# A change to a kernel

A Trainium2 kernel in raw Bass. Each change is traced through the code before it is run; then its result is given, and at the end why.

## The inputs

From the reference program:

~~~python
kernel_name = 'mk_seq_postln_d1_jaxref_r8_e4ae38'
~~~

The reference program's inputs, by name, type and shape:

~~~text
L0_attn_hidden_states: float32 [1, 1024, 512]
L0_attn_w_in: float32 [1284, 512]
L0_attn_conv_w: float32 [768, 4]
L0_attn_conv_b: float32 [768]
L0_attn_A_log: float32 [4]
L0_attn_D: float32 [4]
L0_attn_dt_bias: float32 [4]
L0_attn_w_out: float32 [512, 512]
L0_attn_ln1_w: float32 [512]
L0_attn_ln2_w: float32 [512]
L0_attn_gate_w: float32 [1792, 512]
L0_attn_up_w: float32 [1792, 512]
L0_attn_down_w: float32 [512, 1792]
L0_ffn_W_gate: float32 [1376, 512]
L0_ffn_W_up: float32 [1376, 512]
L0_ffn_W_down: float32 [512, 1376]
~~~

## The kernel

This version passes the check below. Parts that the changes do not touch are left out, as marked.

~~~python
from contextlib import ExitStack
import numpy as np
import concourse.bass as bass
from concourse import mybir
F32 = mybir.dt.float32
F32R = mybir.dt.float32r
ALU = mybir.AluOpType
ACT = mybir.ActivationFunctionType
P = 128
L = 1024
DM = 512
KT = DM // P
H = 4
NCH = L // P
NHALF = 2
CPH = NCH // NHALF
HT = L // NHALF
TAPS = 4
HALO = TAPS - 1
CONV = 6
EPS = 1e-5
NEVER = -1e30
F_MLP, F_FFN = 1792, 1376
T_MLP = F_MLP // P
T_FFN = -(-F_FFN // P)
IN_TILES = [("dt", 0), ("conv", 1), ("conv", 0), ("conv", 2), ("conv", 3), ("conv", 4),
            ("conv", 5), ("z", 0), ("z", 1), ("z", 2), ("z", 3), ("pad", 0)]
IN_PAIRS = len(IN_TILES) // 2
STAGES = [(IN_PAIRS, H, T_MLP, 0), (IN_PAIRS, H, T_MLP, 1),
          (IN_PAIRS + T_MLP, H + T_MLP, T_FFN, 0), (IN_PAIRS + T_MLP, H + T_MLP, T_FFN, 1)]
BASE = [0, T_MLP, 2 * T_MLP, 2 * T_MLP + T_FFN]
STEPS = 2 * (T_MLP + T_FFN)
U0 = NHALF * IN_PAIRS
CONSTS = 5
SOFT_STEPS = 24
BETWEEN = {(-1, 2): (0,), (0, 0): (1,), (0, 1): (2,), (1, 0): (3,), (1, 1): (4,), (1, 2): (5,),
           (2, 0): (6,), (2, 1): (7,), (2, 2): (8,), (3, 1): (9,), (3, 2): (10,)}
CONV_ORDER = [j for kind, j in IN_TILES if kind == "conv"]
IN_COUNT = len(IN_TILES) - 1
ATANH = [1.0 / (2 * n + 1) for n in range(8)]
def build(nc, x, pairs, downs, conv_w, conv_b, a_log, d_skip, dt_bias, ln1, ln2, out):
    ctx = ExitStack()
    with ctx:
        def sb(name, shape, dt=F32):
            return ctx.enter_context(nc.sbuf_tensor(name, shape, dt))
        def sem(name):
            return ctx.enter_context(nc.semaphore(name))
        resid = sb("resid", [P, NCH, DM])
        act_hi = sb("act_hi", [P, NHALF, KT, HT], F32R)
        act_lo = sb("act_lo", [P, NHALF, KT, HT], F32R)
        zs = sb("zs", [P, NHALF, H, HT])
        cin = sb("cin", [P, CONV, HALO + HT])
        xbc = sb("xbc", [P, NHALF, CONV, HT])
        wo_hi = sb("wo_hi", [P, H, DM], F32R)
        wo_lo = sb("wo_lo", [P, H, DM], F32R)
        pair_raw = sb("pair_raw", [P, 2, 2, KT, P])
        pair_hi = sb("pair_hi", [P, 2, 2, KT, P], F32R)
# ... lines 58 to 102 left out
        rstd = sb("rstd", [P, CPH])
        shift = sb("shift", [P, CPH])
# ... lines 105 to 108 left out
        bank = [ctx.enter_context(nc.psum_tensor(f"bank{i}", [P, DM], F32)) for i in range(8)]
        B_IN = bank[0:2]
        B_S, B_D, B_E, B_Y, B_ST, B_O = bank[2:8]
        B_ACC = bank[2:6]
        B_BX = bank[1]
        B_NT = [bank[6], bank[7]]
        def in_bank(half, i):
            return B_IN[0 if half else i % 2]
        def x_bank(c):
            return [B_E, B_O, B_Y, B_ST][c] if c < CPH else [B_E, B_O][c % 2]
        def heads(b):
            return b[:, :].rearrange("p (h q) -> p h q", h=H)
# ... lines 121 to 126 left out
        phi, plo, pair_used, dhi, dlo, down_used = map(
            sem, ("pair_hi_rdy", "pair_lo_rdy", "pair_used", "down_hi_rdy", "down_lo_rdy", "down_used"))
# ... lines 129 to 132 left out
        cin_rdy, halo_rdy, tap_dve, conv_rdy, car_pre = map(
            sem, ("cin_rdy", "halo_rdy", "tap_dve", "conv_rdy", "car_pre"))
        dtt_ps, dt_sum, soft, dt_exp = map(sem, ("dtt_ps", "dt_sum", "soft", "dt_exp"))
        bxt_ps, bx_rdy = sem("bxt_ps"), sem("bx_rdy")
        r_rdy, s_ps, d_ps, e_ps, dec_exp, car_exp, end_rdy = map(
            sem, ("r_rdy", "s_ps", "d_ps", "e_ps", "dec_exp", "car_exp", "end_rdy"))
        att_mul, att_d, ce_rdy, xs_rdy = map(sem, ("att_mul", "att_d", "ce_rdy", "xs_rdy"))
        y_ps, st_ps, st_rdy, y_rdy, y_hi_s, y_lo_s = map(
            sem, ("y_ps", "st_ps", "state_rdy", "y_rdy", "y_hi_rdy", "y_lo_rdy"))
        o_ps, hid_rdy, hx_rdy, h2_rdy, h2t_ps, h2t_hi, h2t_lo = map(
            sem, ("o_ps", "hid_rdy", "hx_rdy", "h2_rdy", "h2t_ps", "h2t_hi", "h2t_lo"))
        up_ps, gate_ps, silu_rdy, g_rdy, g_hi_s, g_lo_s = map(
            sem, ("up_ps", "gate_ps", "silu_rdy", "g_rdy", "g_hi_rdy", "g_lo_rdy"))
        acc_ps, acc_free, bn_rdy, mv_rdy, ve_rdy, rstd_rdy, ln_rdy, lt_ps, lt_hi, lt_lo = map(
            sem, ("acc_ps", "acc_free", "bn_rdy", "mv_rdy", "ve_rdy", "rstd_rdy", "ln_rdy", "lt_ps", "lt_hi", "lt_lo"))
        minus_mean, shift_rdy = sem("minus_mean"), sem("shift_rdy")
        out_done = sem("out_done")
        def per_head(t):
            return t.rearrange("p (a h) -> p a h", a=1).to_broadcast([P, CPH, H])
        def wait(eng, s, value):
            if not isinstance(value, int) or value > 0:
                eng.wait_ge(s, value)
        block = ctx.enter_context(nc.Block())
        @block.sync
        def _(sp):
            def load_pair(u, tile, slot):
                wait(sp, plo, u - 1)
                sp.dma_start(pair_raw[:, slot, :, :, :], pairs[tile]).then_inc(pair_in[slot], 16)
            def load_down(v, tile, slot):
                wait(sp, dlo, v - 1)
                sp.dma_start(down_raw[:, slot, :], downs[tile]).then_inc(down_in[slot], 16)
            for c in range(CPH):
                sp.dma_start(resid[:, c, :], x[c]).then_inc(x_in[c], 16)
                if c == 0:
                    sp.dma_start(ln_b[:, :], ln1.to_broadcast([P, DM])).then_inc(ln1_in, 16)
            load_pair(0, 0, 0)
            load_pair(1, 1, 1)
            for dst, src in ((cw[:, :, :], conv_w), (cb[:, :], conv_b),
                             (dtb_b[:, :], dt_bias.to_broadcast([P, H])),
                             (neg_a[:, :], a_log.to_broadcast([P, H])),
                             (dskip_b[:, :], d_skip.to_broadcast([P, H]))):
                sp.dma_start(dst, src).then_inc(consts_in, 16)
            for c in range(CPH, NCH):
                sp.dma_start(resid[:, c, :], x[c]).then_inc(x_in[c], 16)
            load_down(0, 0, 0)
            load_down(1, 1, 1)
            for u in range(2, U0 + 2):
                load_pair(u, u % IN_PAIRS if u < U0 else IN_PAIRS + u - U0, u % 2)
                if u == 9:
                    sp.wait_ge(xn_rdy, NCH)
                    sp.dma_start(ln_b[:, :], ln2.to_broadcast([P, DM])).then_inc(ln2_in, 16)
                if u == 6:
                    load_down(2, 2, 0)
                    load_down(3, 3, 1)
            load_down(H, H, 0)
            for s, (p0, d0, n, half) in enumerate(STAGES):
                b = BASE[s]
                looped = (n - 2) // 2
                with sp.Fori(0, looped) as i:
                    for j in range(2):
                        load_pair(i * 2 + (U0 + b + j + 2), i * 2 + (p0 + j + 2), (b + j) % 2)
                        load_down(i * 2 + (H + b + j + 1), i * 2 + (d0 + j + 1), (b + j + 1) % 2)
                for k in range(2 * looped, n):
                    g = b + k
                    following = STAGES[s + 1] if s + 1 < len(STAGES) else None
                    if k + 2 < n:
                        load_pair(U0 + g + 2, p0 + k + 2, g % 2)
                    elif following:
                        load_pair(U0 + g + 2, following[0] + k + 2 - n, g % 2)
                    if k + 1 < n:
                        load_down(H + g + 1, d0 + k + 1, (g + 1) % 2)
                    elif following:
                        load_down(H + g + 1, following[1], (g + 1) % 2)
            for half in range(NHALF):
                for t in range(CPH):
                    wait(sp, ln_rdy, (NHALF + half) * CPH + t + 1)
                    sp.dma_start(out[half * CPH + t], resid[:, half * CPH + t, :]).then_inc(out_done, 16)
            sp.wait_ge(out_done, 16 * NCH)
        @block.gpsimd
        def _(pool):
            pool.memset(ident[:, :], 0.0).then_inc(zeroed, 1)
            pool.memset(half_neg[:, :], -0.5).then_inc(zeroed, 1)
            pool.memset(minus_one[:, :], -1.0).then_inc(zeroed, 1)
            pool.wait_ge(zeroed, 3)
            pool.affine_select(out=ident[:, :], in_=ident[:, :], compare_op=ALU.not_equal, fill=1.0,
                               base=0, pattern=[[-1, P]], channel_multiplier=1).then_inc(masks, 1)
            pool.memset(strict_f[:, :], 0.0).then_inc(zeroed, 1)
# ... lines 220 to 230 left out
            def rms_of(which, n, squares, count):
                pool.wait_ge(squares, count)
                pool.tensor_scalar(rms[:, which, count - 1:count], ssq[:, which, count - 1:count],
                                   1.0 / DM, EPS, ALU.mult, ALU.add).then_inc(ms_rdy, 1)
                pool.wait_ge(ms_rdy, n + 1)
                pool.tensor_tensor(rms[:, which, count - 1:count], rms[:, which, count - 1:count],
                                   half_neg[:, :], ALU.pow).then_inc(rms_rdy, 1)
            for c in range(CPH):
                rms_of(0, c, xsq, c + 1)
            for j, (hi_signal, signal) in enumerate(((first_hi, first_lo), (phi, plo))):
                pool.wait_ge(hi_signal, 1)
                pool.tensor_tensor(pair_lo[:, 0, j, :, :], pair_raw[:, 0, j, :, :],
                                   pair_hi[:, 0, j, :, :].bitcast(F32), ALU.subtract).then_inc(signal, 1)
            pool.wait_ge(masks, 4)
            pool.wait_ge(consts_in, CONSTS * 16)
# ... lines 246 to 253 left out
                def step(instruction):
                    instruction.then_inc(soft, 1)
                    done[0] += 1
                    pool.wait_ge(soft, done[0])
# ... lines 258 to 278 left out
            def out_weight_lo(v):
                pool.wait_ge(dhi, v + 1)
                pool.tensor_tensor(wo_lo[:, v, :], down_raw[:, v % 2, :], wo_hi[:, v, :].bitcast(F32), ALU.subtract)\
                    .then_inc(dlo, 1)
            def tri_times_a(n):
                half, c = divmod(n, CPH)
                pool.wait_ge(soft, SOFT_STEPS * (half + 1))
                wait(pool, e_ps, n)
                pool.tensor_tensor(
                    r_hl[:, :, :, :].rearrange("p s h q -> p (s h) q"),
                    tri[:, :].rearrange("p (a q) -> p a q", a=1).to_broadcast([P, 2 * H, P]),
                    a_hl[:, half, c, :, :].bitcast(F32).rearrange("p s (h a) -> p (s h) a", a=1)
                        .to_broadcast([P, 2 * H, P]),
                    ALU.mult).then_inc(r_rdy, 1)
            def decays(n):
                half, c = divmod(n, CPH)
                pool.wait_ge(dec_exp, n + 1)
                wait(pool, xs_rdy, n - 1)
                pool.tensor_tensor(to_end[:, n % 2, :], decay[:, :, P - 1], dt_c[:, half, c, :], ALU.mult)\
                    .then_inc(end_rdy, 1)
                pool.wait_ge(car_exp, n + 1)
                wait(pool, y_ps, n)
                pool.tensor_tensor(ce[:, :, :], carry[:, :, :],
                                   xbc[:, half, 2:CONV, c * P:(c + 1) * P], ALU.mult).then_inc(ce_rdy, 1)
            softplus(0)
            tri_times_a(0)
# ... lines 305 to 317 left out
                    pool.wait_ge(hid_rdy, it)
                    pool.tensor_tensor(resid[:, it - 1, :], resid[:, it - 1, :], hid[:, :], ALU.add)\
                        .then_inc(hx_rdy, 1)
            for s in range(len(STAGES)):
                for t in range(CPH):
                    n = s * CPH + t
                    pool.wait_ge(mv_rdy, n + 1)
                    pool.tensor_scalar(rstd[:, t:t + 1], mv[:, t, 1:2], EPS, None, ALU.add)\
                        .then_inc(ve_rdy, 1)
                    if s == len(STAGES) - 1:
                        pool.tensor_scalar(shift[:, t:t + 1], mv[:, t, 0:1], -1.0, None, ALU.mult)\
                            .then_inc(minus_mean, 1)
                    pool.wait_ge(ve_rdy, n + 1)
                    pool.tensor_tensor(rstd[:, t:t + 1], rstd[:, t:t + 1], half_neg[:, :], ALU.pow)\
                        .then_inc(rstd_rdy, 1)
                    if s == len(STAGES) - 1:
                        pool.wait_ge(minus_mean, t + 1)
                        pool.wait_ge(rstd_rdy, n + 1)
                        pool.tensor_tensor(shift[:, t:t + 1], shift[:, t:t + 1], rstd[:, t:t + 1], ALU.mult)\
                            .then_inc(shift_rdy, 1)
        @block.tensor
        def _(pe):
            def three(dst, w_hi, w_lo, m_hi, m_lo, start, stop):
                pe.matmul(dst, w_hi, m_hi, start=start, stop=False)
                pe.matmul(dst, w_hi, m_lo, start=False, stop=False)
                return pe.matmul(dst, w_lo, m_hi, start=False, stop=stop)
            def transpose_chunk(dst, src, signal):
                for k in range(KT):
                    last = pe.transpose(dst[:, k * P:(k + 1) * P], src[:, k * P:(k + 1) * P], ident[:, :])
                last.then_inc(signal, 1)
            def x_t(c):
                pe.wait_ge(xn_rdy, c + 1)
                if c >= CPH:
                    wait(pe, xt_lo, c - 1 if c >= CPH + 2 else CPH)
                transpose_chunk(x_bank(c), normed[:, c % 2, :], xt_ps)
            def project(half, i):
                u, j = half * IN_PAIRS + i // 2, i % 2
                n = half * IN_COUNT + i
                if n == 0:
                    pe.wait_ge(first_lo, 1)
                else:
                    pe.wait_ge(plo, u + 1)
                wait(pe, in_free, n if half else n - 1)
                for k in range(KT):
                    last = three(in_bank(half, i)[:, :], pair_hi[:, u % 2, j, k, :], pair_lo[:, u % 2, j, k, :],
                                 act_hi[:, half, k, :], act_lo[:, half, k, :], k == 0, k == KT - 1)
                last.then_inc(in_ps, 1)
            def dt_t(half):
                pe.wait_ge(in_free, half * IN_COUNT + 1)
                wait(pe, dec_exp, 2 * half)
                for c in range(CPH):
                    last = pe.transpose(B_D[:, c * P:(c + 1) * P], dt_row[:, c * P:(c + 1) * P], ident[:, :])
                last.then_inc(dtt_ps, 1)
            def bx_t(n):
                half, c = divmod(n, CPH)
                pe.wait_ge(conv_rdy, half * CONV + 2)
                if n == 0:
                    pe.wait_ge(in_free, IN_COUNT - 1)
                wait(pe, bx_rdy, n)
                for i, tile in enumerate((1, 0)):
                    last = pe.transpose(B_BX[:, i * P:(i + 1) * P], xbc[:, half, tile, c * P:(c + 1) * P],
                                        ident[:, :])
                last.then_inc(bxt_ps, 1)
            def flat(t):
                return t.rearrange("p h q -> p (h q)")
            def scores(n):
                half, c = divmod(n, CPH)
                tok = slice(c * P, (c + 1) * P)
                pe.wait_ge(conv_rdy, (half + 1) * CONV)
                wait(pe, att_mul, n)
                pe.matmul(B_S[:, :], xbc[:, half, 1, tok], xbc[:, half, 2:CONV, tok], start=True, stop=True)\
                    .then_inc(s_ps, 1)
                wait(pe, dec_exp, n)
                if n == 0:
                    pe.wait_ge(dt_sum, 1)
                    pe.wait_ge(ones_rdy, 4)
                if n == 2:
                    pe.wait_ge(dt_sum, 3)
                pe.matmul(B_D[:, :], ident_r[:, :], flat(never[:, :, :]), start=True, stop=False)
                pe.wait_ge(r_rdy, n + 1)
                for i in range(2):
                    last = pe.matmul(B_D[:, :], strict[:, :], flat(r_hl[:, i, :, :]), start=False, stop=i == 1)
                last.then_inc(d_ps, 1)
                if n == 0:
                    pe.wait_ge(xt_lo, NCH)
                wait(pe, car_exp, n)
                for i in range(2):
                    last = pe.matmul(B_E[:, :], ones[:, :], flat(r_hl[:, i, :, :]), start=i == 0, stop=i == 1)
                last.then_inc(e_ps, 1)
            def mix(n):
                pe.wait_ge(ce_rdy, n + 1)
                wait(pe, st_rdy, n)
                wait(pe, y_rdy, n)
                if n == 0:
                    pe.wait_ge(zeroed, 8)
                for h in range(H):
                    pe.matmul(B_Y[:, h * P:(h + 1) * P], state[:, h, :], ce[:, h, :],
                              start=h == 0, stop=False, skip_group_check=True)
                pe.wait_ge(att_d, n + 1)
                pe.wait_ge(bx_rdy, n + 1)
                pe.matmul(B_Y[:, :], bx[:, n % 2, 1, :], flat(att[:, n % 2, :, :]), start=False, stop=True,
                          skip_group_check=True).then_inc(y_ps, 1)
                if n < NCH - 1:
                    pe.wait_ge(xs_rdy, n + 1)
                    wait(pe, h2t_lo, n - 2)
                    pe.matmul(B_ST[:, :], bx[:, n % 2, 0, :], flat(xs[:, n % 2, :, :]), start=True, stop=True)\
                        .then_inc(st_ps, 1)
            def out_proj(n):
                if n == 0:
                    pe.wait_ge(dlo, H)
                pe.wait_ge(y_lo_s, n + 1)
                wait(pe, hid_rdy, n)
                for h in range(H):
                    last = three(B_O[:, :], y_hl[:, n % 2, 0, h, :], y_hl[:, n % 2, 1, h, :], wo_hi[:, h, :], wo_lo[:, h, :],
                                 h == 0, h == H - 1)
                last.then_inc(o_ps, 1)
            def h2_t(n):
                pe.wait_ge(h2_rdy, n + 1)
                pe.wait_ge(st_rdy, min(n + 3, NCH - 1))
                wait(pe, h2t_lo, n)
                transpose_chunk(B_ST, normed[:, n % 2, :], h2t_ps)
            def fill(it, place):
                for i in BETWEEN.get((it, place), ()):
                    project(1, i)
            pe.wait_ge(masks, 1)
            for c in range(CPH):
                x_t(c)
            pe.wait_ge(xt_lo, CPH)
            for i in range(IN_COUNT):
                project(0, i)
                if i == 1:
                    dt_t(0)
                if i % 2 and i < 8:
                    x_t(CPH + i // 2)
            bx_t(0)
            scores(0)
            pe.wait_ge(xt_lo, NCH)
            fill(-1, 2)
            bx_t(1)
            for it in range(NCH):
                if it + 1 < NCH:
                    scores(it + 1)
                fill(it, 0)
                if it == 0:
                    dt_t(1)
                mix(it)
                fill(it, 1)
                if it + 2 < NCH:
                    bx_t(it + 2)
                if it >= 1:
                    out_proj(it - 1)
                if it >= 2:
                    h2_t(it - 2)
                fill(it, 2)
            def gate_up(i, c, half):
                pe.wait_ge(plo, i * 2 + (c + U0 + 1))
                for j, (freed, signal) in enumerate(((silu_rdy, gate_ps), (g_rdy, up_ps))):
                    if c == 0 and j == 0:
                        pe.wait_ge(in_free, NHALF * IN_COUNT)
                    elif c == 0:
                        pe.wait_ge(bx_rdy, NCH)
                    else:
                        pe.wait_ge(freed, i * 2 + c)
                    for k in range(KT):
                        last = three(B_IN[j][:, :], pair_hi[:, c % 2, j, k, :], pair_lo[:, c % 2, j, k, :],
                                     act_hi[:, half, k, :], act_lo[:, half, k, :], k == 0, k == KT - 1)
                    last.then_inc(signal, 1)
# ... lines 485 to 494 left out
            def ln_t(half, part):
                for t in (2 * part, 2 * part + 1):
                    n = half * CPH + t
                    pe.wait_ge(ln_rdy, n + 1)
                    wait(pe, lt_lo, n - 1)
                    transpose_chunk(B_NT[n % 2], resid[:, n, :], lt_ps)
# ... lines 501 to 531 left out
        def _(act):
            def split_pair(i, c):
                act.wait_ge(pair_in[c % 2], i * 16 + 16 * (c // 2 + 1))
                act.activation(pair_hi[:, c % 2, :, :, :].rearrange("p j k f -> p (j k f)"),
                               pair_raw[:, c % 2, :, :, :].rearrange("p j k f -> p (j k f)"), ACT.Copy)\
                    .then_inc(phi, 1)
            def split_down(i, c, dst):
                act.wait_ge(down_in[c % 2], i * 16 + 16 * (c // 2 + 1))
                act.activation(dst, down_raw[:, c % 2, :], ACT.Copy).then_inc(dhi, 1)
            def square(src, which, c, signal):
                wait(act, xsq, NCH * which)
                wait(act, signal, c)
                act.activation(junk[:, :], src, ACT.Square, accum_out=ssq[:, which, c:c + 1])\
                    .then_inc(signal, 1)
            def transposed_hi(ps, count, b, n, signal):
                half, c = divmod(n, CPH)
                act.wait_ge(ps, count)
                act.activation(act_hi[:, half, :, c * P:(c + 1) * P], heads(b), ACT.Copy).then_inc(signal, 1)
            def conv_silu(half, m):
                j = CONV_ORDER[m]
                act.wait_ge(tap_dve, HALO * (half * CONV + m + 1))
                act.activation(xbc[:, half, j, :], xbc[:, half, j, :], ACT.Silu).then_inc(conv_rdy, 1)
            def leave(half, i):
                n = half * IN_COUNT + i
                kind, j = IN_TILES[i]
                act.wait_ge(in_ps, n + 1)
                b = in_bank(half, i)
                if kind == "dt":
                    wait(act, dtt_ps, half)
                    act.activation(dt_row[:, :], b[:, :], ACT.Copy).then_inc(in_free, 1)
                elif kind == "conv":
                    if half:
                        act.wait_ge(tap_dve, HALO * i)
                        act.activation(cin[:, j, 0:HALO], cin[:, j, HT:HT + HALO], ACT.Copy)\
                            .then_inc(halo_rdy, 1)
                        act.wait_ge(halo_rdy, i)
                    act.activation(cin[:, j, HALO:HALO + HT], b[:, :], ACT.Copy).then_inc(cin_rdy, 1)
                    act.activation(xbc[:, half, j, :], b[:, :], ACT.Identity,
                                   scale=cw[:, j, HALO:TAPS], bias=cb[:, j:j + 1]).then_inc(in_free, 1)
                else:
                    act.activation(zs[:, half, j, :], b[:, :], ACT.Silu).then_inc(in_free, 1)
                if i % 2 or i == IN_COUNT - 1:
                    split_pair(0, half * IN_PAIRS + i // 2 + 2)
            def dt_exps(half):
                act.wait_ge(dt_sum, 2 * half + 2)
                act.activation(dv[:, 1, :, :], dv[:, 1, :, :], ACT.Exp).then_inc(dt_exp, 1)
            def exps(n):
                act.wait_ge(d_ps, n + 1)
                wait(act, att_mul, n)
                wait(act, end_rdy, n)
                act.activation(decay[:, :, :], heads(B_D), ACT.Exp).then_inc(dec_exp, 1)
                act.wait_ge(e_ps, n + 1)
                wait(act, ce_rdy, n)
                act.activation(carry[:, :, :], heads(B_E), ACT.Exp).then_inc(car_pre, 1)
                act.wait_ge(car_pre, n + 1)
                wait(act, st_rdy, n - 1)
                act.activation(carry_last[:, n % 2, :], carry[:, :, P - 1], ACT.Copy).then_inc(car_exp, 1)
            def bx_copy(n):
                act.wait_ge(bxt_ps, n + 1)
                wait(act, y_ps, n - 1)
                wait(act, st_ps, n - 1)
                act.activation(bx[:, n % 2, :, :], B_BX[:, 0:2 * P].rearrange("p (i q) -> p i q", i=2), ACT.Copy)\
                    .then_inc(bx_rdy, 1)
            def scale_x(n):
                act.wait_ge(bx_rdy, n + 1)
                act.wait_ge(end_rdy, n + 1)
                wait(act, st_ps, n - 1)
                for h in range(H):
                    last = act.activation(xs[:, n % 2, h, :], bx[:, n % 2, 1, :], ACT.Copy,
                                          scale=to_end[:, n % 2, h:h + 1])
                last.then_inc(xs_rdy, 1)
            def y_hi(n):
                act.wait_ge(y_rdy, n + 1)
                wait(act, o_ps, n - 1)
                act.activation(y_hl[:, n % 2, 0, :, :], y[:, :, :], ACT.Copy).then_inc(y_hi_s, 1)
            def leave_between(it, place):
                for i in BETWEEN.get((it, place), ()):
                    leave(1, i)
            def h2_hi(n):
                transposed_hi(h2t_ps, n + 1, B_ST, n, h2t_hi)
            def square_hid(n):
                act.wait_ge(hid_rdy, n + 1)
                square(hid[:, :], 1, n, hsq)
            for c in range(CPH):
                act.wait_ge(x_in[c], 16)
                square(resid[:, c, :], 0, c, xsq)
            for c in range(CPH):
                transposed_hi(xt_ps, c + 1, x_bank(c), c, xt_hi)
                if c == 1:
                    act.wait_ge(pair_in[0], 16)
                    act.activation(pair_hi[:, 0, 0, :, :], pair_raw[:, 0, 0, :, :], ACT.Copy).then_inc(first_hi, 1)
                    act.activation(pair_hi[:, 0, 1, :, :], pair_raw[:, 0, 1, :, :], ACT.Copy).then_inc(phi, 1)
            split_pair(0, 1)
            act.wait_ge(consts_in, CONSTS * 16)
            act.activation(neg_a[:, :], neg_a[:, :], ACT.Exp).then_inc(aexp_rdy, 1)
            for c in range(CPH, NCH):
                act.wait_ge(x_in[c], 16)
                square(resid[:, c, :], 0, c, xsq)
            for p in range(IN_PAIRS):
                for i in range(2 * p, min(2 * p + 2, IN_COUNT)):
                    leave(0, i)
                if p == 1:
                    dt_exps(0)
                if p == 3:
                    for m in range(CONV - 1):
                        conv_silu(0, m)
                if p == 4:
                    conv_silu(0, CONV - 1)
                if p in (3, 4):
                    for v in (2 * p - 6, 2 * p - 5):
                        split_down(0, v, wo_hi[:, v, :])
                if p < CPH:
                    transposed_hi(xt_ps, CPH + p + 1, x_bank(CPH + p), CPH + p, xt_hi)
            bx_copy(0)
            exps(0)
            leave_between(-1, 2)
            scale_x(0)
            bx_copy(1)
            for it in range(NCH):
                if it + 1 < NCH:
                    exps(it + 1)
                leave_between(it, 0)
                if it + 1 < NCH - 1:
                    scale_x(it + 1)
                if it == 0:
                    dt_exps(1)
                leave_between(it, 1)
                if it == 2:
                    for m in range(3, CONV):
                        conv_silu(1, m)
                if it + 2 < NCH:
                    bx_copy(it + 2)
                y_hi(it)
                if it >= 1:
                    square_hid(it - 1)
                if it >= 2:
                    h2_hi(it - 2)
                leave_between(it, 2)
                if it == 1:
                    for m in range(3):
                        conv_silu(1, m)
                if it == 4:
                    split_down(0, H, down_hi[:, 0, :])
            def gated_step(i, c):
                act.wait_ge(gate_ps, i * 2 + (c + 1))
                if c:
                    act.wait_ge(g_rdy, i * 2 + c)
                act.activation(gate_s, B_IN[0][:, :], ACT.Silu).then_inc(silu_rdy, 1)
                if c < STEPS - 2:
                    act.wait_ge(up_ps, i * 2 + (c + 1))
                    split_pair(i, c + U0 + 2)
                act.wait_ge(g_rdy, i * 2 + (c + 1))
                act.activation(g_hl[c % 2][:, 0, :], gated, ACT.Copy).then_inc(g_hi_s, 1)
                if c < STEPS - 1:
                    if c:
                        act.wait_ge(down_used, i * 2 + c)
                    split_down(i, c + H + 1, down_hi[:, (c + 1) % 2, :])
            def ln_hi(half, part):
                for t in (2 * part, 2 * part + 1):
                    n = half * CPH + t
                    transposed_hi(lt_ps, n + 1, B_NT[n % 2], n, lt_hi)
            for s, (p0, d0, n, half) in enumerate(STAGES):
                b = BASE[s]
                if s == 0:
                    act.wait_ge(att_mul, NCH)
                    act.wait_ge(end_rdy, NCH)
                gated_step(0, b)
# ... lines 699 to 703 left out
                    h2_hi(NCH - 1)
                for part, (first, end) in enumerate(loops(s)):
                    with act.Fori(first, end) as i:
                        for j in range(2):
                            gated_step(i, b + 2 + j)
                    if s in (1, 2) and part < 2:
                        ln_hi(s - 1, part)
                for k in range(2 * end + 2, n):
                    gated_step(0, b + k)
            for t in range(CPH):
                act.wait_ge(shift_rdy, t + 1)
                act.activation(resid[:, half * CPH + t, :], resid[:, half * CPH + t, :], ACT.Identity,
                               scale=rstd[:, t:t + 1], bias=shift[:, t:t + 1]).then_inc(ln_rdy, 1)
        @block.vector
        def _(dve):
            def f32(t):
                return t.bitcast(F32)
            def pair_rest(i, c):
                dve.wait_ge(phi, i * 2 + (c + 1))
                dve.tensor_tensor(pair_lo[:, c % 2, :, :, :].rearrange("p j k f -> p (j k f)"),
                                  pair_raw[:, c % 2, :, :, :].rearrange("p j k f -> p (j k f)"),
                                  f32(pair_hi[:, c % 2, :, :, :].rearrange("p j k f -> p (j k f)")),
                                  ALU.subtract).then_inc(plo, 1)
            def down_rest(i, c, hi, lo):
                dve.wait_ge(dhi, i * 2 + (c + 1))
                dve.tensor_tensor(lo, down_raw[:, c % 2, :], f32(hi), ALU.subtract).then_inc(dlo, 1)
            def x_norm(c):
                dve.wait_ge(rms_rdy, c + 1)
                if c == 0:
                    dve.wait_ge(ln1_in, 16)
                wait(dve, xt_ps, c - 1)
                dve.scalar_tensor_tensor(out=normed[:, c % 2, :], in0=resid[:, c, :], scalar=rms[:, 0, c:c + 1],
                                         in1=ln_b[:, :], op0=ALU.mult, op1=ALU.mult).then_inc(xn_rdy, 1)
            def transposed_lo(hi_signal, count, b, n, signal):
                half, c = divmod(n, CPH)
                tok = slice(c * P, (c + 1) * P)
                dve.wait_ge(hi_signal, count)
                dve.tensor_tensor(act_lo[:, half, :, tok], heads(b), f32(act_hi[:, half, :, tok]), ALU.subtract)\
                    .then_inc(signal, 1)
            def taps(half, m):
                j = CONV_ORDER[m]
                dve.wait_ge(in_free, half * IN_COUNT + m + 2)
                if half == 0 and m == 0:
                    dve.wait_ge(zeroed, 8)
                for k in range(HALO):
                    wait(dve, tap_dve, HALO * (half * CONV + m) + k)
                    dve.scalar_tensor_tensor(out=xbc[:, half, j, :], in0=cin[:, j, k:k + HT],
                                             scalar=cw[:, j, k:k + 1], in1=xbc[:, half, j, :],
                                             op0=ALU.mult, op1=ALU.add).then_inc(tap_dve, 1)
            def dt_bias_sum(half):
                dve.wait_ge(dtt_ps, half + 1)
                if half == 0:
                    dve.wait_ge(consts_in, CONSTS * 16)
                wait(dve, soft, SOFT_STEPS * half)
                v, e = dv[:, 0, :, :], dv[:, 1, :, :]
                dve.tensor_tensor(v, heads(B_D)[:, :, 0:H], per_head(dtb_b[:, :]), ALU.add).then_inc(dt_sum, 1)
                dve.wait_ge(dt_sum, 2 * half + 1)
                dve.scalar_tensor_tensor(out=e, in0=v, scalar=-1.0, in1=v, op0=ALU.mult, op1=ALU.min)\
                    .then_inc(dt_sum, 1)
            def attention(n):
                half, c = divmod(n, CPH)
                dve.wait_ge(s_ps, n + 1)
                dve.wait_ge(dec_exp, n + 1)
                if c == 0:
                    dve.wait_ge(soft, SOFT_STEPS * (half + 1))
                wait(dve, y_ps, n - 1)
                for h in range(H):
                    last = dve.scalar_tensor_tensor(out=att[:, n % 2, h, :], in0=B_S[:, h * P:(h + 1) * P],
                                                    scalar=dt_c[:, half, c, h:h + 1], in1=decay[:, h, :],
                                                    op0=ALU.mult, op1=ALU.mult)
                last.then_inc(att_mul, 1)
                dve.wait_ge(att_mul, n + 1)
                if n == 0:
                    dve.wait_ge(diag_rdy, 1)
                dve.tensor_tensor(att[:, n % 2, :, :], att[:, n % 2, :, :], dskip_diag[:, :, :], ALU.add)\
                    .then_inc(att_d, 1)
            def y_gate(n):
                half, c = divmod(n, CPH)
                dve.wait_ge(in_free, (half + 1) * IN_COUNT)
                dve.wait_ge(y_ps, n + 1)
                wait(dve, y_lo_s, n)
                dve.tensor_tensor(y[:, :, :], heads(B_Y), zs[:, half, :, c * P:(c + 1) * P], ALU.mult)\
                    .then_inc(y_rdy, 1)
            def y_rest(n):
                dve.wait_ge(y_hi_s, n + 1)
                dve.tensor_tensor(y_hl[:, n % 2, 1, :, :], y[:, :, :], f32(y_hl[:, n % 2, 0, :, :]), ALU.subtract)\
                    .then_inc(y_lo_s, 1)
            def update_state(n):
                dve.wait_ge(st_ps, n + 1)
                dve.wait_ge(car_exp, n + 1)
                wait(dve, st_rdy, n)
                for h in range(H):
                    last = dve.scalar_tensor_tensor(out=state[:, h, :], in0=state[:, h, :],
                                                    scalar=carry_last[:, n % 2, h:h + 1],
                                                    in1=B_ST[:, h * P:(h + 1) * P], op0=ALU.mult, op1=ALU.add)
                last.then_inc(st_rdy, 1)
            def hidden(n):
                dve.wait_ge(o_ps, n + 1)
                wait(dve, hx_rdy, n)
                wait(dve, hsq, n)
                wait(dve, h2_rdy, n)
                dve.tensor_tensor(hid[:, :], B_O[:, :], resid[:, n, :], ALU.add).then_inc(hid_rdy, 1)
            def h2_norm(n):
                dve.wait_ge(rms_rdy, NCH + n + 1)
                dve.wait_ge(ln2_in, 16)
                wait(dve, h2t_ps, n - 1)
                if n < 2:
                    dve.wait_ge(xt_ps, NCH)
                dve.scalar_tensor_tensor(out=normed[:, n % 2, :], in0=hid[:, :], scalar=rms[:, 1, n:n + 1],
                                         in1=ln_b[:, :], op0=ALU.mult, op1=ALU.mult).then_inc(h2_rdy, 1)
            def h2_lo(n):
                transposed_lo(h2t_hi, n + 1, B_ST, n, h2t_lo)
            def tiles_rest(it, place):
                for i in BETWEEN.get((it, place), ()):
                    if i % 2 or i == IN_COUNT - 1:
                        pair_rest(0, IN_PAIRS + i // 2 + 2)
            x_norm(0)
            x_norm(1)
            for c in range(CPH):
                if c + 2 < CPH:
                    x_norm(c + 2)
                transposed_lo(xt_hi, c + 1, x_bank(c), c, xt_lo)
            dve.wait_ge(plo, 1)
            pair_rest(0, 1)
            x_norm(CPH)
            x_norm(CPH + 1)
# ... lines 830 to 832 left out
            dve.tensor_scalar(ones[:, :], strict_f[:, :], 0.0, 1.0, ALU.mult, ALU.add).then_inc(ones_rdy, 1)
            dve.tensor_copy(never[:, :, :], never_f[:, :].rearrange("p (a q) -> p a q", a=1)
                            .to_broadcast([P, H, P])).then_inc(ones_rdy, 1)
            dve.wait_ge(aexp_rdy, 1)
            dve.tensor_scalar(neg_a[:, :], neg_a[:, :], -1.0, None, ALU.mult).then_inc(nega_rdy, 1)
            dve.wait_ge(nega_rdy, 1)
            for p in range(IN_PAIRS):
                if p == 0:
                    dt_bias_sum(0)
                for m in (2 * p - 1, 2 * p):
                    if 0 <= m < CONV:
                        taps(0, m)
                pair_rest(0, p + 2)
                if p < CPH:
                    transposed_lo(xt_hi, CPH + p + 1, x_bank(CPH + p), CPH + p, xt_lo)
                if p < 2:
                    x_norm(CPH + p + 2)
            attention(0)
            tiles_rest(-1, 2)
            for it in range(NCH):
                if it >= 2:
                    h2_norm(it - 2)
                if it + 1 < NCH:
                    attention(it + 1)
                if it == 0:
                    taps(1, 0)
                    dt_bias_sum(1)
                elif it == 1:
                    taps(1, 2)
                elif it == 2:
                    taps(1, 4)
                    taps(1, 5)
                tiles_rest(it, 0)
                y_gate(it)
                if it + 1 < NCH:
                    update_state(it)
                y_rest(it)
                tiles_rest(it, 1)
                if it == 0:
                    taps(1, 1)
                if it >= 1:
                    hidden(it - 1)
                if it >= 2:
                    h2_lo(it - 2)
                if it == 1:
                    taps(1, 3)
                tiles_rest(it, 2)
                if it == 4:
                    down_rest(0, H, down_hi[:, 0, :], down_lo[:, 0, :])
            def gated_step(i, c):
                dve.wait_ge(silu_rdy, i * 2 + (c + 1))
                dve.wait_ge(up_ps, i * 2 + (c + 1))
                if c:
                    dve.wait_ge(g_lo_s, i * 2 + c)
                dve.tensor_tensor(gated, B_IN[1][:, :], gate_s, ALU.mult).then_inc(g_rdy, 1)
                if c < STEPS - 2:
                    pair_rest(i, c + U0 + 2)
                dve.wait_ge(g_hi_s, i * 2 + (c + 1))
                dve.tensor_tensor(g_hl[c % 2][:, 1, :], gated, f32(g_hl[c % 2][:, 0, :]), ALU.subtract)\
                    .then_inc(g_lo_s, 1)
                if c < STEPS - 1:
                    down_rest(i, c + H + 1, down_hi[:, (c + 1) % 2, :], down_lo[:, (c + 1) % 2, :])
            def join(s, t):
                n = STAGES[s][3] * CPH + t
                if t < CPH - 1:
                    dve.wait_ge(acc_ps, s * (CPH - 1) + t + 1)
                else:
                    dve.wait_ge(down_used, BASE[s] + STAGES[s][2])
                dve.wait_ge(hx_rdy, NCH)
                dve.tensor_tensor(resid[:, n, :], B_ACC[t][:, :], resid[:, n, :], ALU.add).then_inc(acc_free, 1)
            def moments(s, t):
                count = s * CPH + t + 1
                dve.wait_ge(acc_free, count)
                dve.bn_stats(bn[:, t, :], resid[:, STAGES[s][3] * CPH + t, :]).then_inc(bn_rdy, 1)
                dve.wait_ge(bn_rdy, count)
                dve.bn_aggr(mv[:, t, :], bn[:, t, :]).then_inc(mv_rdy, 1)
            def ln_apply(s, t):
                n = STAGES[s][3] * CPH + t
                dve.wait_ge(rstd_rdy, s * CPH + t + 1)
                dve.tensor_scalar(resid[:, n, :], resid[:, n, :], mv[:, t, 0:1], rstd[:, t:t + 1],
                                  ALU.subtract, ALU.mult).then_inc(ln_rdy, 1)
            def ln_lo(half, part):
                for t in (2 * part, 2 * part + 1):
                    n = half * CPH + t
                    transposed_lo(lt_hi, n + 1, B_NT[n % 2], n, lt_lo)
            h2_norm(NCH - 2)
            for s, (p0, d0, n, half) in enumerate(STAGES):
# ... lines 920 to 936 left out
                for part, (first, end) in enumerate(loops(s)):
                    with dve.Fori(first, end) as i:
                        for j in range(2):
                            gated_step(i, b + 2 + j)
                    if s in (1, 2) and part < 2:
                        ln_lo(s - 1, part)
                for k in range(2 * end + 2, n):
                    gated_step(0, b + k)
            join(s, 0)
            for t in range(CPH):
                if t + 1 < CPH:
                    join(s, t + 1)
                moments(s, t)
def loops(s):
    pairs = (STAGES[s][2] - 2) // 2 - (s == len(STAGES) - 1)
    cuts = [0, pairs // 3, 2 * (pairs // 3), pairs] if s in (1, 2) else [0, pairs]
    return list(zip(cuts, cuts[1:]))
def _feature_tiles(w, tiles):
    padded = np.zeros((tiles * P, DM), w.dtype)
    padded[:w.shape[0]] = w
    return padded.reshape(tiles, P, KT, P).transpose(0, 3, 2, 1)
def _down_tiles(w, tiles):
    padded = np.zeros((tiles * P, DM), w.dtype)
    padded[:w.shape[1]] = w.T
    return padded.reshape(tiles, P, DM)
def kernel(**inputs):
# ... lines 963 to 987 left out
    args = [nc.dram_tensor(k, v.shape, F32, kind="ExternalInput").ap() for k, v in arrays.items()]
    out = nc.dram_tensor("out", (NCH, P, DM), F32, kind="ExternalOutput").ap()
# ... lines 990 to 993 left out
~~~

## The check

Each version is built for the chip and then run in the instruction-level simulator with its race detector on. The run must end, and the outputs must be finite and agree with the reference within bounds. A version can fail by a data race, a semaphore race, a deadlock, NaN or inf, wrong values, a read of memory that it has not written, or a refusal by the build. The simulator fills memory that was never written with NaN and refuses most reads of bytes that still belong to an earlier tile.

## Change 1, to the kernel above

~~~diff
--- before.py
+++ after.py
@@ -33,8 +33,8 @@
 U0 = NHALF * IN_PAIRS
 CONSTS = 5
 SOFT_STEPS = 24
-BETWEEN = {(-1, 2): (0,), (0, 0): (1,), (0, 1): (2,), (1, 0): (3,), (1, 1): (4,), (1, 2): (5,),
-           (2, 0): (6,), (2, 1): (7,), (2, 2): (8,), (3, 1): (9,), (3, 2): (10,)}
+BETWEEN = {(-1, 4): 0, (0, 0): 1, (0, 1): 2, (1, 0): 3, (1, 1): 4, (1, 2): 5,
+           (2, 0): 6, (2, 1): 7, (2, 2): 8, (2, 3): 9, (2, 4): 10}
 CONV_ORDER = [j for kind, j in IN_TILES if kind == "conv"]
 IN_COUNT = len(IN_TILES) - 1
 ATANH = [1.0 / (2 * n + 1) for n in range(8)]
@@ -145,7 +145,7 @@
             sem, ("up_ps", "gate_ps", "silu_rdy", "g_rdy", "g_hi_rdy", "g_lo_rdy"))
         acc_ps, acc_free, bn_rdy, mv_rdy, ve_rdy, rstd_rdy, ln_rdy, lt_ps, lt_hi, lt_lo = map(
             sem, ("acc_ps", "acc_free", "bn_rdy", "mv_rdy", "ve_rdy", "rstd_rdy", "ln_rdy", "lt_ps", "lt_hi", "lt_lo"))
-        minus_mean, shift_rdy = sem("minus_mean"), sem("shift_rdy")
+        minus_mean, shift_rdy, act_ln_rdy = sem("minus_mean"), sem("shift_rdy"), sem("act_ln_rdy")
         out_done = sem("out_done")
         def per_head(t):
             return t.rearrange("p (a h) -> p a h", a=1).to_broadcast([P, CPH, H])
@@ -205,7 +205,12 @@
                         load_down(H + g + 1, following[1], (g + 1) % 2)
             for half in range(NHALF):
                 for t in range(CPH):
-                    wait(sp, ln_rdy, (NHALF + half) * CPH + t + 1)
+                    if half == 0:
+                        sp.wait_ge(ln_rdy, NHALF * CPH + t + 1)
+                    elif t < CPH - 1:
+                        sp.wait_ge(act_ln_rdy, t + 1)
+                    else:
+                        sp.wait_ge(ln_rdy, (NHALF + 1) * CPH + 1)
                     sp.dma_start(out[half * CPH + t], resid[:, half * CPH + t, :]).then_inc(out_done, 16)
             sp.wait_ge(out_done, 16 * NCH)
         @block.gpsimd
@@ -324,13 +329,14 @@
                     pool.wait_ge(mv_rdy, n + 1)
                     pool.tensor_scalar(rstd[:, t:t + 1], mv[:, t, 1:2], EPS, None, ALU.add)\
                         .then_inc(ve_rdy, 1)
-                    if s == len(STAGES) - 1:
+                    on_act = s == len(STAGES) - 1 and t < CPH - 1
+                    if on_act:
                         pool.tensor_scalar(shift[:, t:t + 1], mv[:, t, 0:1], -1.0, None, ALU.mult)\
                             .then_inc(minus_mean, 1)
                     pool.wait_ge(ve_rdy, n + 1)
                     pool.tensor_tensor(rstd[:, t:t + 1], rstd[:, t:t + 1], half_neg[:, :], ALU.pow)\
                         .then_inc(rstd_rdy, 1)
-                    if s == len(STAGES) - 1:
+                    if on_act:
                         pool.wait_ge(minus_mean, t + 1)
                         pool.wait_ge(rstd_rdy, n + 1)
                         pool.tensor_tensor(shift[:, t:t + 1], shift[:, t:t + 1], rstd[:, t:t + 1], ALU.mult)\
@@ -383,10 +389,6 @@
             def scores(n):
                 half, c = divmod(n, CPH)
                 tok = slice(c * P, (c + 1) * P)
-                pe.wait_ge(conv_rdy, (half + 1) * CONV)
-                wait(pe, att_mul, n)
-                pe.matmul(B_S[:, :], xbc[:, half, 1, tok], xbc[:, half, 2:CONV, tok], start=True, stop=True)\
-                    .then_inc(s_ps, 1)
                 wait(pe, dec_exp, n)
                 if n == 0:
                     pe.wait_ge(dt_sum, 1)
@@ -404,6 +406,10 @@
                 for i in range(2):
                     last = pe.matmul(B_E[:, :], ones[:, :], flat(r_hl[:, i, :, :]), start=i == 0, stop=i == 1)
                 last.then_inc(e_ps, 1)
+                pe.wait_ge(conv_rdy, (half + 1) * CONV)
+                wait(pe, att_mul, n)
+                pe.matmul(B_S[:, :], xbc[:, half, 1, tok], xbc[:, half, 2:CONV, tok], start=True, stop=True)\
+                    .then_inc(s_ps, 1)
             def mix(n):
                 pe.wait_ge(ce_rdy, n + 1)
                 wait(pe, st_rdy, n)
@@ -437,8 +443,8 @@
                 wait(pe, h2t_lo, n)
                 transpose_chunk(B_ST, normed[:, n % 2, :], h2t_ps)
             def fill(it, place):
-                for i in BETWEEN.get((it, place), ()):
-                    project(1, i)
+                if (it, place) in BETWEEN:
+                    project(1, BETWEEN[it, place])
             pe.wait_ge(masks, 1)
             for c in range(CPH):
                 x_t(c)
@@ -452,7 +458,7 @@
             bx_t(0)
             scores(0)
             pe.wait_ge(xt_lo, NCH)
-            fill(-1, 2)
+            fill(-1, 4)
             bx_t(1)
             for it in range(NCH):
                 if it + 1 < NCH:
@@ -462,13 +468,15 @@
                     dt_t(1)
                 mix(it)
                 fill(it, 1)
+                if it >= 1:
+                    out_proj(it - 1)
+                fill(it, 2)
+                if it >= 2:
+                    h2_t(it - 2)
+                fill(it, 3)
                 if it + 2 < NCH:
                     bx_t(it + 2)
-                if it >= 1:
-                    out_proj(it - 1)
-                if it >= 2:
-                    h2_t(it - 2)
-                fill(it, 2)
+                fill(it, 4)
             def gate_up(i, c, half):
                 pe.wait_ge(plo, i * 2 + (c + U0 + 1))
                 for j, (freed, signal) in enumerate(((silu_rdy, gate_ps), (g_rdy, up_ps))):
@@ -605,8 +613,8 @@
                 wait(act, o_ps, n - 1)
                 act.activation(y_hl[:, n % 2, 0, :, :], y[:, :, :], ACT.Copy).then_inc(y_hi_s, 1)
             def leave_between(it, place):
-                for i in BETWEEN.get((it, place), ()):
-                    leave(1, i)
+                if (it, place) in BETWEEN:
+                    leave(1, BETWEEN[it, place])
             def h2_hi(n):
                 transposed_hi(h2t_ps, n + 1, B_ST, n, h2t_hi)
             def square_hid(n):
@@ -617,10 +625,10 @@
                 square(resid[:, c, :], 0, c, xsq)
             for c in range(CPH):
                 transposed_hi(xt_ps, c + 1, x_bank(c), c, xt_hi)
-                if c == 1:
+                if c == 0:
                     act.wait_ge(pair_in[0], 16)
                     act.activation(pair_hi[:, 0, 0, :, :], pair_raw[:, 0, 0, :, :], ACT.Copy).then_inc(first_hi, 1)
-                    act.activation(pair_hi[:, 0, 1, :, :], pair_raw[:, 0, 1, :, :], ACT.Copy).then_inc(phi, 1)
+            act.activation(pair_hi[:, 0, 1, :, :], pair_raw[:, 0, 1, :, :], ACT.Copy).then_inc(phi, 1)
             split_pair(0, 1)
             act.wait_ge(consts_in, CONSTS * 16)
             act.activation(neg_a[:, :], neg_a[:, :], ACT.Exp).then_inc(aexp_rdy, 1)
@@ -644,7 +652,7 @@
                     transposed_hi(xt_ps, CPH + p + 1, x_bank(CPH + p), CPH + p, xt_hi)
             bx_copy(0)
             exps(0)
-            leave_between(-1, 2)
+            leave_between(-1, 4)
             scale_x(0)
             bx_copy(1)
             for it in range(NCH):
@@ -655,21 +663,23 @@
                     scale_x(it + 1)
                 if it == 0:
                     dt_exps(1)
+                if it == 2:
+                    for m in range(CONV - 2):
+                        conv_silu(1, m)
                 leave_between(it, 1)
                 if it == 2:
-                    for m in range(3, CONV):
+                    for m in range(CONV - 2, CONV):
                         conv_silu(1, m)
-                if it + 2 < NCH:
-                    bx_copy(it + 2)
                 y_hi(it)
                 if it >= 1:
                     square_hid(it - 1)
+                leave_between(it, 2)
                 if it >= 2:
                     h2_hi(it - 2)
-                leave_between(it, 2)
-                if it == 1:
-                    for m in range(3):
-                        conv_silu(1, m)
+                leave_between(it, 3)
+                if it + 2 < NCH:
+                    bx_copy(it + 2)
+                leave_between(it, 4)
                 if it == 4:
                     split_down(0, H, down_hi[:, 0, :])
             def gated_step(i, c):
@@ -710,10 +720,10 @@
                         ln_hi(s - 1, part)
                 for k in range(2 * end + 2, n):
                     gated_step(0, b + k)
-            for t in range(CPH):
+            for t in range(CPH - 1):
                 act.wait_ge(shift_rdy, t + 1)
                 act.activation(resid[:, half * CPH + t, :], resid[:, half * CPH + t, :], ACT.Identity,
-                               scale=rstd[:, t:t + 1], bias=shift[:, t:t + 1]).then_inc(ln_rdy, 1)
+                               scale=rstd[:, t:t + 1], bias=shift[:, t:t + 1]).then_inc(act_ln_rdy, 1)
         @block.vector
         def _(dve):
             def f32(t):
@@ -814,9 +824,9 @@
             def h2_lo(n):
                 transposed_lo(h2t_hi, n + 1, B_ST, n, h2t_lo)
             def tiles_rest(it, place):
-                for i in BETWEEN.get((it, place), ()):
-                    if i % 2 or i == IN_COUNT - 1:
-                        pair_rest(0, IN_PAIRS + i // 2 + 2)
+                i = BETWEEN.get((it, place), 0)
+                if i % 2 or i == IN_COUNT - 1:
+                    pair_rest(0, IN_PAIRS + i // 2 + 2)
             x_norm(0)
             x_norm(1)
             for c in range(CPH):
@@ -839,19 +849,21 @@
             for p in range(IN_PAIRS):
                 if p == 0:
                     dt_bias_sum(0)
-                for m in (2 * p - 1, 2 * p):
-                    if 0 <= m < CONV:
-                        taps(0, m)
+                if 0 <= 2 * p - 1 < CONV:
+                    taps(0, 2 * p - 1)
                 pair_rest(0, p + 2)
+                if 2 * p < CONV:
+                    taps(0, 2 * p)
                 if p < CPH:
                     transposed_lo(xt_hi, CPH + p + 1, x_bank(CPH + p), CPH + p, xt_lo)
                 if p < 2:
                     x_norm(CPH + p + 2)
             attention(0)
-            tiles_rest(-1, 2)
             for it in range(NCH):
                 if it >= 2:
                     h2_norm(it - 2)
+                if it == 2:
+                    taps(1, 4)
                 if it + 1 < NCH:
                     attention(it + 1)
                 if it == 0:
@@ -860,7 +872,6 @@
                 elif it == 1:
                     taps(1, 2)
                 elif it == 2:
-                    taps(1, 4)
                     taps(1, 5)
                 tiles_rest(it, 0)
                 y_gate(it)
@@ -872,11 +883,13 @@
                     taps(1, 1)
                 if it >= 1:
                     hidden(it - 1)
+                tiles_rest(it, 2)
                 if it >= 2:
                     h2_lo(it - 2)
                 if it == 1:
                     taps(1, 3)
-                tiles_rest(it, 2)
+                tiles_rest(it, 3)
+                tiles_rest(it, 4)
                 if it == 4:
                     down_rest(0, H, down_hi[:, 0, :], down_lo[:, 0, :])
             def gated_step(i, c):
@@ -947,6 +960,7 @@
                 if t + 1 < CPH:
                     join(s, t + 1)
                 moments(s, t)
+            ln_apply(s, CPH - 1)
 def loops(s):
     pairs = (STAGES[s][2] - 2) // 2 - (s == len(STAGES) - 1)
     cuts = [0, pairs // 3, 2 * (pairs // 3), pairs] if s in (1, 2) else [0, pairs]
~~~

### Trace

1. The diff in order:
   - `BETWEEN` becomes scalar-valued; tile 0 moves to (-1,4), tiles 9 and 10 to (2,3) and (2,4).
   - New semaphore `act_ln_rdy`; the SP output waits are split between it and `ln_rdy`.
   - Pool computes `shift` only for t<3 of the last stage.
   - `scores`: the B_S matmul, with its `conv_rdy` and `att_mul` waits, goes after the B_D and B_E matmuls.
   - PE loop order is now mix, fill1, out_proj, fill2, h2_t, fill3, bx_t, fill4. ACT follows it.
   - First weight split: `first_hi` moves to c==0, the `phi` half goes after the loop.
   - `conv_silu(1, m)` is now all at it==2: 0..3 before place 1, 4..5 after it.
   - DVE: `pair_rest(0,p+2)` goes before `taps(0,2p)`; `taps(1,4)` goes before `attention(3)`; five `tiles_rest` places; a final `ln_apply(s, CPH-1)`.
   - Lines of down, kernel and softplus, and part of the Pool loop, are left out; the verdict does not rest on them.

2. Are all eleven tiles issued alike on PE, ACT and DVE? PE visits (-1,4), then places 0..4 of each trip. ACT calls `leave_between` with the same keys in the same order. The DVE default 0 fails `i % 2 or i == IN_COUNT - 1`, so a missing key does nothing, and the dropped `tiles_rest(-1, 2)` concerned tile 0, which also did nothing. Places 0 to 4 are all called on DVE, so i=1,3,5,7,9,10 produce pairs 8,9,10,11,12,13.

3. Weight pairs. Before the loop, `pair_rest` covers up to u=7, so `plo`=8. Tile 1 at (0,0) gives 9, tile 3 at (1,0) gives 10, tile 5 at (1,2) gives 11, tile 7 at (2,1) gives 12. Tiles 8 and 9 use u=10 and need 11; tile 10 uses u=11 and needs 12. Each value comes from an earlier place. `split_pair(0,12)` overwrites slot 0 after `act.wait_ge(in_ps, n + 1)` for tile 9, the last user of u=10. `split_pair(0,13)` overwrites slot 1 after tile 10, the sole tile of u=11. SP's `load_pair(12)` waits `plo` 11 and `load_pair(13)` waits 12, both reached before the ACT splits that need them. No slot is overwritten early.

4. Could trip 2 form a cycle?
   - PE: scores(3), tile 6, mix(2), tile 7, out_proj(1), tile 8, h2_t(0), tile 9, bx_t(4), tile 10.
   - ACT: exps(3), leave 6, scale_x(3), conv_silu 0..3, leave 7, conv_silu 4..5, y_hi(2), square_hid(1), leave 8, h2_hi(0), leave 9, bx_copy(4), leave 10.
   - DVE: h2_norm(0), taps(1,4), attention(3), taps(1,5), y_gate(2), update_state(2), y_rest(2), pair 11, hidden(1), h2_lo(0), pair 12, pair 13.

   `taps(1,4)` waits `in_free` 11+4+2=17, which is tile 5, left at (1,2). `taps(1,5)` waits 18, which is tile 6, left before any conv_silu. conv_silu m=3 waits `tap_dve` 3*10=30, finished by `taps(1,3)` in trip 1; m=5 waits 36 from `taps(1,5)`, which needs nothing later on ACT. leave 7 needs mix(2), whose `att_d` 3 came from attention(2) in trip 1. y_rest(2) needs y_hi(2), which needs only y_gate(2) besides. h2_t(0) needs `st_rdy` 3 from update_state(2). bx_t(4) needs `conv_rdy` 8, met by conv_silu(1,1), and `bx_rdy` 4 from trip 1. Every edge points to something already issued, so this trip drains.

5. Other trips. Trip 0: bx_t(2) needs `conv_rdy` 2, and bx_copy(2) needs `y_ps` 1 and `st_ps` 1, given by mix(0). dt_t(1) needs `in_free` 12 from leave(1,0), done at (-1,4). Trip 1: tile 5 follows out_proj(0) on PE, and leave 5 follows square_hid(0) on ACT; hidden(0) lies before `tiles_rest(1,2)` on DVE. Trip 3: scores(4) waits `conv_rdy` 12, finished in trip 2. Trip 4: y_gate(4) waits `in_free` 22, finished in trip 2. Last: trip 5 issues bx_t(7), and bx_copy(7) needs `y_ps` 6 and `st_ps` 6, both from mix(5).

6. What did the old place of B_S protect? B_D still waits `dec_exp` n, plus `dt_sum` 1 or 3 where dt_t wrote the bank; B_E waits `xt_lo` NCH and `car_exp`; B_S keeps `wait(pe, att_mul, n)`. `r_hl` is rewritten after `e_ps`, and the matmul moved behind it does not read `r_hl`. attention still waits `s_ps`.

7. One indirect reader remains: Pool's `ce` reads `xbc[:, half, 2:CONV, ...]` and waits only `car_exp` and `y_ps`. Formerly `d_ps` came behind PE's `conv_rdy` wait; now it does not. Can `ce` read before the Silu? `car_exp` n+1 is raised by ACT in `exps(n)`. For n=0, `exps(0)` comes after all conv_silu(0, m) on ACT; for n=4, `exps(4)` is in trip 3, after all conv_silu(1, m) in trip 2. The Trainium skill's PSUM page calls the ScalarE queue strict FIFO and says an engine-attached increment fires at completion. So the `car_exp` increment follows those Silus, and the read is ordered by `pool.wait_ge(car_exp, n + 1)`.

8. Buffers around the moved bx and conv work. bx_copy(it+2) overwrites `bx[:, it % 2]`: scale_x(it), whose `xs_rdy` mix(it) waits for, and PE's readers are covered by `wait(act, y_ps, n - 1)` and `wait(act, st_ps, n - 1)`. B_BX is bank 1, while half 1 projects into bank 0 only. B_ST: h2_t(n) waits `st_rdy` n+3, and mix(n) waits `h2t_lo` n-2; out_proj keeps `hid_rdy`. These waits travel with their functions.

9. Early section. `pair_hi[:, 0, 1]` is written after the loop, behind `act.wait_ge(pair_in[0], 16)` at c==0. Pool takes `first_hi`, then `phi`; PE project(0,0) waits `first_lo`, project(0,1) `plo` 1. SP issues pair 0 with no blocking wait. With `pair_rest(0,p+2)` before `taps(0,2p)`, DVE waits `phi` p+3 from leave(0,2p+1), which in half 0 does not wait on taps. conv_silu at p==3 needs taps 0..4, issued by p=2. The swap is harmless.

10. Output tail. `ln_rdy` reaches 12 after three stages of four by the DVE `ln_apply` pattern; the calls themselves sit in left-out lines, and SP's half 0 values 9..12 are unchanged. The final `ln_apply(3,3)` waits `rstd_rdy` 16 and makes 13, equal to SP's `(NHALF + 1) * CPH + 1`. ACT now raises `act_ln_rdy` 1..3 for t=0..2, and SP waits exactly those. Does anything still want more from `ln_rdy`? PE's `ln_t` waits at most 8. Pool raises `shift_rdy` three times and ACT waits three. In `ln_apply`, `resid[:, 7, :]`, `mv[:, 3, 0:1]` and `rstd[:, 3:4]` are SBUF operands; `rstd_rdy` 16 comes from Pool after `mv_rdy` 16, after DVE's bn_aggr. So the earlier reads and writes are finished, and t=3 no longer reads `shift`.

11. Weighing: no fault followed to an end. The riskiest new access is Pool's read of `xbc` in `decays`, no longer covered by PE's `conv_rdy` wait; ACT's order ahead of `car_exp` closes it. The remaining risk is the left-out Pool loop order. The forecast is that the version will pass.

Verdict before the run: it passes the check (chance of passing: 88 in 100).

### Result

The version passed the check.

## Why change 1 passed

A near version failed with a semaphore race:

~~~text
SemaphoreRace: DVE (I-4681) increments semaphore 186:ln_rdy from 15 to 16 and is not ordered after SP (I-339)'s wait for it >= 13, which can be met by Activation (I-3673) (incremented it to 13) and also by this update: on hardware the wait may pass after either.
~~~

From that version to this one:

~~~diff
--- before.py
+++ after.py
@@ -146,5 +146,5 @@
         acc_ps, acc_free, bn_rdy, mv_rdy, ve_rdy, rstd_rdy, ln_rdy, lt_ps, lt_hi, lt_lo = map(
             sem, ("acc_ps", "acc_free", "bn_rdy", "mv_rdy", "ve_rdy", "rstd_rdy", "ln_rdy", "lt_ps", "lt_hi", "lt_lo"))
-        minus_mean, shift_rdy = sem("minus_mean"), sem("shift_rdy")
+        minus_mean, shift_rdy, act_ln_rdy = sem("minus_mean"), sem("shift_rdy"), sem("act_ln_rdy")
         out_done = sem("out_done")
         def per_head(t):
@@ -206,5 +206,10 @@
             for half in range(NHALF):
                 for t in range(CPH):
-                    wait(sp, ln_rdy, (NHALF + half) * CPH + t + 1)
+                    if half == 0:
+                        sp.wait_ge(ln_rdy, NHALF * CPH + t + 1)
+                    elif t < CPH - 1:
+                        sp.wait_ge(act_ln_rdy, t + 1)
+                    else:
+                        sp.wait_ge(ln_rdy, (NHALF + 1) * CPH + 1)
                     sp.dma_start(out[half * CPH + t], resid[:, half * CPH + t, :]).then_inc(out_done, 16)
             sp.wait_ge(out_done, 16 * NCH)
@@ -719,5 +724,5 @@
                 act.wait_ge(shift_rdy, t + 1)
                 act.activation(resid[:, half * CPH + t, :], resid[:, half * CPH + t, :], ACT.Identity,
-                               scale=rstd[:, t:t + 1], bias=shift[:, t:t + 1]).then_inc(ln_rdy, 1)
+                               scale=rstd[:, t:t + 1], bias=shift[:, t:t + 1]).then_inc(act_ln_rdy, 1)
         @block.vector
         def _(dve):
~~~

The output tail is where this could most easily have broken. The last stage's normalisation is now done by two engines: ACT applies it for t = 0..2 and DVE's `ln_apply(s, CPH - 1)` for t = 3. In the near version both incremented `ln_rdy`. SP's `wait(sp, ln_rdy, (NHALF + half) * CPH + t + 1)` asked for 13, and the message says Activation's increment to 13 could meet it and that DVE's increment, counted from 15 to 16, could as well, being unordered after the wait. Passing 13 therefore did not say which chunk was finished.

Here ACT increments `act_ln_rdy`, and SP waits on it for 1, 2, 3. `ln_rdy` is left to DVE: 12 after three stages, 13 after the last `ln_apply`, which is the `(NHALF + 1) * CPH + 1` that SP awaits. Each wait now has one engine's in-order increments behind it.

The kernel before the change let ACT do all four chunks of the last stage, so `ln_rdy` 13 to 16 came from ACT alone. The deciding rule, that a wait must not be satisfiable by different unordered increments, comes from the message. On a chip the near version could likely send out a chunk before it is normalised; not run.

The trace in hindsight. The forecast was right. Step 10 decided it, by counting `ln_rdy` to 13 and `act_ln_rdy` to 3 with one engine behind each; it did not name the two-producer race that the split avoids. It says itself that the `ln_apply` calls of stages 0 to 2 stand in left-out lines.

Step 9 is incomplete at "which in half 0 does not wait on taps": `leave` itself has no such wait in half 0, but ACT's order brings one in, since for p = 4, `leave(0, 9)` follows `conv_silu(0, m)` for m = 0..4 at p == 3, which wait for `tap_dve` up to 15. Those taps are issued by p = 2, as the step itself adds. For p = 5 its `leave(0,2p+1)` is false: there is no tile 11, and `phi` 8 comes from `leave(0, 10)`, behind `conv_silu(0, 5)`, whose taps are issued at p = 3. So no cycle arises.

Step 4 is too short at "which needs only y_gate(2) besides": `y_hi(2)` also waits for `o_ps` 1, which `out_proj(0)` gives in trip 1.

The result settles, for the simulator, the step 11 doubt about the Pool order in left-out lines.

To carry over. When a change splits one series of increments between two engines, check each wait on that semaphore for which engine's increment can meet it; a right total does not show that the awaited chunk is finished.
